# A change to a kernel

A Trainium2 kernel in raw Bass. Each change is traced through the code before it is run; then its result is given, and at the end why.

## The inputs

From the reference program:

~~~python
kernel_name = 'mk_xattn_ffn_d4_seqx_r8_0f51ea'
~~~

The reference program's inputs, by name, type and shape:

~~~text
x: float32 [32, 64, 128]
ctx_1024: float32 [32, 64, 128]
mask_BxS2_bf1: bool [32, 64]
mask_BxSxS2_bk0: bool [32, 64, 64]
L0_xattn_Wq: float32 [128, 128]
L0_xattn_bq: float32 [128]
L0_xattn_Wk: float32 [128, 128]
L0_xattn_bk: float32 [128]
L0_xattn_Wv: float32 [128, 128]
L0_xattn_bv: float32 [128]
L0_xattn_Wo: float32 [128, 128]
L0_xattn_bo: float32 [128]
L0_ffn_w1: float32 [128, 512]
L0_ffn_b1: float32 [512]
L0_ffn_w2: float32 [512, 128]
L0_ffn_b2: float32 [128]
L1_xattn_ln_gamma: float32 [128]
L1_xattn_ln_beta: float32 [128]
L1_xattn_w_q: float32 [128, 1024]
L1_xattn_w_kv: float32 [128, 2048]
L1_xattn_w_out: float32 [1024, 128]
L1_xattn_b_out: float32 [128]
L1_xattn_gate: float32 [1]
L1_ffn_router_w: float32 [128, 14]
L1_ffn_router_b: float32 [14]
L1_ffn_shared_w1: float32 [2, 128, 128]
L1_ffn_shared_b1: float32 [2, 128]
L1_ffn_shared_w2: float32 [2, 128, 128]
L1_ffn_shared_b2: float32 [2, 128]
L1_ffn_routed_w1: float32 [14, 128, 128]
L1_ffn_routed_b1: float32 [14, 128]
L1_ffn_routed_w2: float32 [14, 128, 128]
L1_ffn_routed_b2: float32 [14, 128]
L2_xattn_Wg: float32 [128, 8]
L2_xattn_bg: float32 [8]
L2_xattn_W1: float32 [8, 128, 512]
L2_xattn_b1: float32 [8, 512]
L2_xattn_W2: float32 [8, 512, 128]
L2_xattn_b2: float32 [8, 128]
L2_ffn_w_router: float32 [8, 128]
L2_ffn_w_gate: float32 [8, 352, 128]
L2_ffn_w_up: float32 [8, 352, 128]
L2_ffn_w_down: float32 [8, 128, 352]
L3_xattn_Wq: float32 [128, 128]
L3_xattn_Wk: float32 [128, 128]
L3_xattn_Wv: float32 [128, 128]
L3_xattn_Wo: float32 [128, 128]
L3_ffn_w_gate: float32 [384, 128]
L3_ffn_w_up: float32 [384, 128]
L3_ffn_w_down: float32 [128, 384]
~~~

## The kernel

This version passes the check below. Parts that the changes do not touch are left out, as marked.

~~~python
from contextlib import ExitStack
import concourse.bass as bass
from concourse import mybir
ALU = mybir.AluOpType
ACT = mybir.ActivationFunctionType
F32 = mybir.dt.float32
F32R = mybir.dt.float32r
U8 = mybir.dt.uint8
U32, I32 = mybir.dt.uint32, mybir.dt.int32
AX = mybir.AxisListType.X
P = 128
B, S, D = 32, 64, 128
TOK = B * S
NT = TOK // P
GT = 4
NG = NT // GT
GW = GT * P
H = 16
HP = H // 2
TILE = P
NTILE = 2 * TOK // TILE + 7
NB = NTILE + 1
CH = 8
NCH = 2 * NT // CH
# ... lines 25 to 44 left out
        self.done = None
def tile_of(x, t):
    return x[:, bass.ds(t, 1), :].rearrange("p a d -> p (a d)")
def columns(x, t, n):
# ... lines 49 to 54 stand in the diff
    def __call__(self, n):
        return self.sem, self.base + n
CONTINUED = {"routed_hidden_in_psum": "hidden_in_psum", "routed_hidden": "h_ready", "routed_y_in_psum": "y_in_psum",
             "routed_weights_high": "w_high_ready", "routed_weights_split": "w_split", "routed_combined": "combined",
# ... lines 59 to 63 left out
class Shared:
    def __init__(self, nc, ctx):
        self.nc, self.ctx, self.counted = nc, ctx, {}
    def sb(self, name, shape, dt=F32):
        return self.ctx.enter_context(self.nc.sbuf_tensor(name, shape, dt))
# ... lines 69 to 72 left out
    def counted_semaphore(self, name, total):
        if not total:
            return Signal(None, 0)
        name = CONTINUED.get(name, name)
        sem, base = self.counted.get(name) or (self.sem(name), 0)
        self.counted[name] = (sem, base + total)
        return Signal(sem, base)
class Norm:
    def __init__(self, sh, sb, tag, m, kind="norm"):
        self.st, self.mv = sb(f"{tag}_stats", [P, 2, 6]), sb(f"{tag}_meanvar", [P, 2, 2])
# ... lines 83 to 85 left out
        self.rstd_ready = sh.counted_semaphore(f"{kind}_rstd_ready", NT)
        self.nhalf, self.passed = m.nhalf, m.passed
    def stats(self, dve, x, t, p):
        if past(t, 2):
            dve.wait_ge(*self.rstd_ready(t - 1))
        dve.bn_stats(self.st[:, p, :], x).then_inc(self.stats_chain.sem, 1)
        dve.wait_ge(*self.stats_chain(2 * t + 1))
        apart(dve, self)
        dve.bn_aggr(self.mv[:, p, :], self.st[:, p, :]).then_inc(self.stats_chain.sem, 1)
        dve.wait_ge(*self.stats_chain(2 * t + 2))
        dve.tensor_scalar(self.ve[:, p, :], self.mv[:, p, 1:2], EPS, None, ALU.add).then_inc(self.var_ready.sem, 1)
    def rstd(self, pool, t, p, applied):
# ... lines 98 to 100 left out
        pool.tensor_tensor(self.rs[:, p, :], self.ve[:, p, :], self.nhalf[:, :], ALU.pow).then_inc(self.rstd_ready.sem, 1)
    def apply(self, dve, out, x, t, p):
        dve.wait_ge(*self.rstd_ready(t + 1))
        return dve.tensor_scalar(out, x, self.mv[:, p, 0:1], self.rs[:, p, 0:1], ALU.subtract, ALU.mult)
class NormAll:
    def __init__(self, sh, m, split):
# ... lines 107 to 109 left out
        self.rstd_ready = sh.counted_semaphore("all_rstd_ready", NG)
        self.xn_ready = sh.counted_semaphore("all_xn_ready", NG)
        self.xnT_ps = sh.counted_semaphore("all_xnT_in_psum", NG)
        self.xnT_ready = sh.counted_semaphore("all_xnT_ready", NG)
# ... lines 114 to 117 left out
    def tile_stats(self, dve, t):
        out = self.m.stats[:, bass.ds(t, 1), :].rearrange("p o s -> p (o s)")
        dve.bn_stats(out, tile_of(self.m.X, t)).then_inc(self.seen.sem, 1)
    def stats(self, dve, g, seen=False):
        m = self.m
        ts = slice(g * GT, (g + 1) * GT)
# ... lines 124 to 127 left out
    def aggregate(self, dve, g):
        m = self.m
        ts = slice(g * GT, (g + 1) * GT)
        dve.wait_ge(*self.seen(g * GT + GT))
        for t in range(g * GT, (g + 1) * GT):
            dve.bn_aggr(m.meanvar[:, t, :], m.stats[:, t, :]).then_inc(self.aggregated.sem, 1)
        dve.wait_ge(*self.aggregated(g * GT + GT))
        dve.tensor_scalar(m.vareps[:, ts], m.meanvar[:, ts, 1], EPS, None, ALU.add).then_inc(self.var_ready.sem, 1)
    def rstd(self, pool, g):
        m = self.m
        ts = slice(g * GT, (g + 1) * GT)
        pool.wait_ge(*self.var_ready(g + 1))
        pool.tensor_tensor(m.rstd[:, ts], m.vareps[:, ts], m.nhalf[:, :].broadcast_to([P, GT]),
                           ALU.pow).then_inc(self.rstd_ready.sem, 1)
    def apply(self, dve, g):
        m = self.m
        dve.wait_ge(*self.rstd_ready(g + 1))
        for i in range(GT):
# ... lines 146 to 151 stand in the diff
        if g:
            pe.wait_ge(*self.xnT_ready(g))
        for i in range(GT):
            tr = pe.transpose(self.bank[:, i * P:(i + 1) * P], self.m.xn[:, g * GT + i, :], self.m.ident[:, :])
        tr.then_inc(self.xnT_ps.sem, 1)
    def evacuate(self, act, g):
        act.wait_ge(*self.xnT_ps(g + 1))
        cols = slice(g * GW, (g + 1) * GW)
        if self.split:
            act.activation(self.split[0][:, cols], self.bank, ACT.Copy)
        act.activation(self.m.XNT[:, cols], self.bank, ACT.Copy).then_inc(self.xnT_ready.sem, 1)
    def low_part(self, pool, g):
        pool.wait_ge(*self.xnT_ready(g + 1))
        cols = slice(g * GW, (g + 1) * GW)
        hi, lo = self.split
        pool.tensor_tensor(lo[:, cols], self.m.XNT[:, cols], hi[:, cols], ALU.subtract).then_inc(self.split_ready.sem, 1)
def small_head_attention(sh, m, tag, start, w, bias):
    nc = sh.nc
    dh = D // H
    scale = float(dh) ** -0.5
    L = Layer()
    with ExitStack() as scope:
        def sb(name, shape, dt=F32):
            return scope.enter_context(nc.sbuf_tensor(f"{tag}_{name}", shape, dt))
        norm = Norm(sh, sb, f"{tag}_ln", m)
        xn = sb("xn", [P, 2, P])
# ... lines 178 to 187 left out
        on = sb("on", [P, 2, P])
        oT = sb("oT", [P, 2, P])
    J0, J1 = m.banks[0], m.banks[1]
    pS, pP, pO, J2 = m.wide[0], m.wide[1], m.banks[6], m.banks[7]
    sv = pS.rearrange("p a (h k) -> p (a h) k", k=S)
    signal = sh.counted_semaphore
    vones = signal("vones_set", 5)
    xn_ready, xnT_ready, xnT_ps = signal("xn_ready", NT), signal("xnT_ready", NT), signal("xnT_in_psum", NT)
    L.norm = norm
    q_ps, q_ready = signal("q_in_psum", NT), signal("q_ready", NT)
    k_ps, k_ready, kexp_ready = signal("k_in_psum", NT), signal("k_ready", NT), signal("kexp_ready", NT)
# ... lines 199 to 207 left out
    def tensor(pe):
        m.begin(pe, start)
        pe.wait_ge(*m.weights0)
        def turn_x(t, p):
            pe.wait_ge(*xn_ready(t + 1))
            if past(t, 1):
                pe.wait_ge(*q_ready(t))
            else:
                pe.wait_ge(*k_ready(1))
            pe.transpose(J0[:, 0:P], xn[:, p, :], m.ident[:, :]).then_inc(xnT_ps.sem, 1)
# ... lines 218 to 229 left out
        def keys(t, p):
            if past(t, 1):
                pe.wait_ge(*xnT_ready(t))
            pe.matmul(J0[:, 0:P], w["k"], columns(m.ctxT, t, P), start=True, stop=True).then_inc(k_ps.sem, 1)
# ... lines 234 to 252 left out
        def turn_out(t, p):
# ... lines 254 to 256 left out
            pe.transpose(J2[:, 0:P], on[:, p, :], m.ident[:, :]).then_inc(oT_ps.sem, 1)
        def queries(t, p, last=False):
            pe.wait_ge(*xnT_ready(t + 1))
            if not last:
                pe.wait_ge(*k_ready(t + 2))
            pe.matmul(J0[:, 0:P], w["q"], xnT[:, p, :], start=True, stop=True).then_inc(q_ps.sem, 1)
# ... lines 263 to 297 left out
    def scalar(act):
        m.begin(act, start)
        def evac(dst, src, ready, n, done, bias=None):
            act.wait_ge(*ready(n))
            if bias is None:
                act.activation(dst, src, ACT.Copy).then_inc(done.sem, 1)
            else:
                act.activation(dst, src, ACT.Identity, bias=bias).then_inc(done.sem, 1)
        def values(t, p):
# ... lines 307 to 311 left out
            for u in range(2):
                rows = slice(u * S, (u + 1) * S)
                act.activation(vbd[rows, p, :, u::2, 0:dh], J1[rows, 0:P].rearrange("p (b c d) -> p b c d", b=2, d=dh),
                               ACT.Copy).then_inc(v_ready.sem, 1)
# ... lines 316 to 384 left out
    def vector(dve):
        m.begin(dve, start)
        def step(n, p):
# ... lines 388 to 418 left out
            if live(n):
                if past(n, 2):
                    dve.wait_ge(*xnT_ps(n - 1))
                norm.apply(dve, xn[:, p, :], tile_of(m.X, n), n, p).then_inc(xn_ready.sem, 1)
# ... lines 423 to 430 left out
class AheadOfAttention:
    def __init__(self, sh, m, w, store):
# ... lines 433 to 435 left out
        self.k_ps, self.k_ready = sh.counted_semaphore("k_in_psum", NG), sh.counted_semaphore("k_ready", NG)
# ... lines 437 to 443 left out
    def keep_keys(self, act):
        for g in range(NG):
            act.wait_ge(*self.k_ps(g + 1))
            act.activation(self.kT[:, g * GW:(g + 1) * GW], self.m.banks[2 + g], ACT.Copy).then_inc(self.k_ready.sem, 1)
# ... lines 448 to 462 left out
    def keep_values(self, act):
        for g in range(NG):
            act.wait_ge(*self.v_ps(g + 1))
            act.activation(self.v[:, g * GT:(g + 1) * GT, :, :].rearrange("p t b f -> p (t b f)"), self.m.banks[6 + g % 2],
                           ACT.Copy).then_inc(self.v_ready.sem, 1)
def prepared_attention(sh, m, tag, masks, w, ahead):
    nc = sh.nc
    dh = D // H
    scale = float(dh) ** -0.5
    L = Layer()
    with ExitStack() as scope:
        def sb(name, shape, dt=F32):
            return scope.enter_context(nc.sbuf_tensor(f"{tag}_{name}", shape, dt))
# ... lines 476 to 482 left out
        on = sb("on", [P, 2, P])
        oT = sb("oT", [P, 2, P])
    norm = NormAll(sh, m, None)
    norm.bank = m.banks[5]
    L.norm = norm
    pS, pP, pO, J2 = (m.pair0, m.wide[0]), m.wide[1], m.banks[6], m.banks[7]
    free = m.all_written["E3"]
    signal = sh.counted_semaphore
    vones = signal("vones_set", 5)
    q_ps, q_all = signal("q_in_psum", NG), signal("q_ready", NG)
# ... lines 493 to 500 left out
    def tensor(pe):
        pe.wait_ge(*free)
        pe.wait_ge(*masks)
        def queries(g):
            norm.turn(pe, g)
            pe.wait_ge(*norm.xnT_ready(g + 1))
            if g >= 2:
                pe.wait_ge(*q_all(g - 1))
            pe.matmul(m.banks[6 + g % 2], w["q"], m.XNT[:, g * GW:(g + 1) * GW], start=True, stop=True
                      ).then_inc(q_ps.sem, 1)
# ... lines 511 to 527 left out
        def turn_out(t, p):
# ... lines 529 to 531 left out
            pe.transpose(J2[:, 0:P], on[:, p, :], m.ident[:, :]).then_inc(oT_ps.sem, 1)
# ... lines 533 to 548 left out
        def turn_probs(t, p):
# ... lines 550 to 552 left out
            for c in range(HP):
                tr = pe.transpose(pP[:, c // 4, c % 4 * P:c % 4 * P + P],
                                  prob[:, p, 2 * c:2 * c + 2, :].rearrange("p h k -> p (h k)"), m.ident[:, :])
                if c % 4 == 3:
                    tr.then_inc(probT_ps.sem, 1)
        def step(n, p):
# ... lines 559 to 562 left out
                turn_out(n - 3, q)
            if live(n - 2):
                weigh_values(n - 2, p)
            if live(n - 3):
# ... lines 567 to 573 stand in the diff
        scores(1, 1)
        queries(3)
# ... lines 576 to 586 stand in the diff
            for u in range(2):
                rows = slice(u * S, (u + 1) * S)
                act.activation(vbd[rows, p, :, u::2, 0:dh],
                               ahead.v[rows, bass.ds(t, 1), :, :].rearrange("p o b (c d) -> p (o b) c d", d=dh),
                               ACT.Copy).then_inc(vbd_ready.sem, 1)
        def exps(t, p):
            act.wait_ge(*sub_ready(t + 1))
            pr = prob[:, p].rearrange("p h k -> p (h k)")
            act.activation(pr, pr, ACT.Exp, scale=scale).then_inc(prob_ready.sem, 1)
        def step(n, p):
            q = 1 - p
            if live(n - 3):
                t = n - 3
                act.wait_ge(*oT_ps(t + 1))
                if past(t, 2):
                    act.wait_ge(*out_ps(t - 1))
                act.activation(oT[:, q, :], J2[:, 0:P], ACT.Copy).then_inc(oT_ready.sem, 1)
            if live(n - 1):
                values(n - 1, q)
            if live(n - 1):
                t = n - 1
                if past(t, 2):
                    act.wait_ge(*o_ps(t - 1))
                for half in range(2):
                    act.wait_ge(*probT_ps(2 * t + half + 1))
                    act.activation(probT[:, q, 4 * half:4 * half + 4, :].rearrange("p c q -> p (c q)"), pP[:, half, :],
# ... lines 613 to 623 stand in the diff
        pool.memset(vbd[:, :, :, :, :].rearrange("p a b h d -> p (a b h d)"), 0.0).then_inc(vones.sem, 1)
        for u in range(2):
            for a in range(2):
                pool.wait_ge(*vones(1 + 2 * u + a))
                pool.memset(vbd[u * S:(u + 1) * S, a, :, u::2, dh:dh + 1], 1.0).then_inc(vones.sem, 1)
        pool.wait_ge(*vones(5))
        pool.wait_ge(*ahead.k_ready(NG))
        def spread_keys(t, p):
            if past(t, 2):
                pool.wait_ge(*scores_ready(t - 1))
            for b in range(2):
                kk = ahead.kT[:, bass.ds(t * P + b * S, S)].rearrange("p (o k) -> p o k", o=1)
# ... lines 636 to 639 left out
        def queries(t, p):
            pool.wait_ge(*q_all(t // GT + 1 if isinstance(t, int) and t < LO else NG))
            pool.tensor_copy(qT[:, p, :], columns(m.XNT, t, P)).then_inc(qT_ready.sem, 1)
        def step(n, p):
            if live(n):
                spread_keys(n, p)
                queries(n, p)
        for t in range(2):
            spread_keys(t, t)
        for g in range(3):
            norm.rstd(pool, g)
        for t in range(2):
            queries(t, t)
        norm.rstd(pool, 3)
        pipeline(pool, step, LO, HI, NT, 2)
        for g in range(NG - 1):
# ... lines 656 to 661 stand in the diff
        def step(n, p):
            q = 1 - p
            if live(n - 4):
                t = n - 4
                dve.wait_ge(*out_ps(t + 1))
                xt = tile_of(m.X, t)
# ... lines 668 to 682 left out
            if live(n - 5):
                dve.wait_ge(*x_done(n - 4))
                after.tile_stats(dve, n - 5)
# ... lines 686 to 701 left out
def wide_head_attention(sh, m, tag, start, w):
    nc = sh.nc
    dh = 64
    scale = float(dh) ** -0.5
    L = Layer()
    with ExitStack() as scope:
        def sb(name, shape, dt=F32):
            return scope.enter_context(nc.sbuf_tensor(f"{tag}_{name}", shape, dt))
# ... lines 710 to 712 left out
        xn = sb("xn", [P, 2, P])
# ... lines 714 to 723 left out
        on = sb("on", [P, 2, H * dh])
        oT = sb("oT", [P, 2, HP, P])
        tmp = sb("tmp", [P, 2, P])
    J0, J1 = m.banks[0], m.banks[1]
# ... lines 728 to 734 left out
    signal = sh.counted_semaphore
    x1_ready, xn_ready, xnT_ready, xnT_ps = signal("x1_ready", NT), signal("xn_ready", NT), signal("xnT_ready", NT), signal("xnT_in_psum", NT)
    q_ps, q_ready = signal("q_in_psum", 2 * NT), signal("q_ready", 2 * NT)
    k_ps, k_ready = signal("k_in_psum", 2 * NT), signal("k_ready", 2 * NT)
# ... lines 739 to 750 left out
    def tensor(pe):
# ... lines 752 to 762 left out
        def values(t, p):
            pe.wait_ge(*ctx1_ready(t + 1))
            wv = w["v"].rearrange("p (c u d) -> p c u d", u=2, d=dh)
            for b in range(2):
                if before_end(t, 2):
                    pe.wait_ge(*k_ready(2 * t + b + 5))
# ... lines 769 to 776 left out
        def turn_x(t, p):
            pe.wait_ge(*xn_ready(t + 1))
            if past(t, 2):
                pe.wait_ge(*v_ready(2 * t - 2))
            else:
                pe.wait_ge(*k_ready(2 * t + 2))
            pe.transpose(J0[:, 0:P], xn[:, p, :], m.ident[:, :]).then_inc(xnT_ps.sem, 1)
        def queries(t, p):
            pe.wait_ge(*xnT_ready(t + 1))
            for j in range(2):
                if j == 0:
                    if past(t, 2):
                        pe.wait_ge(*v_ready(2 * t - 3))
                    else:
                        pe.wait_ge(*k_ready(2 * t + 1))
                for c in range(4):
                    cc = 4 * j + c
                    mm = pe.matmul((J1, J0)[j][:, c * P:(c + 1) * P], w["q"][:, cc * P:(cc + 1) * P], xnT[:, p, :],
                                   start=True, stop=True)
                mm.then_inc(q_ps.sem, 1)
        def scores(t, p):
            pe.wait_ge(*q_ready(2 * t + 2))
            pe.wait_ge(*k_ready(2 * t + 2))
# ... lines 800 to 874 left out
    def scalar(act):
        m.begin(act, start)
        def step(n, p):
            q = 1 - p
            if live(n - 1):
# ... lines 880 to 883 left out
                act.activation(xnT[:, q, :], J0[:, 0:P], ACT.Identity, bias=w["beta"],
                               scale=w["gamma"]).then_inc(xnT_ready.sem, 1)
# ... lines 886 to 985 left out
                dve.scalar_tensor_tensor(out=xt, in0=tmp[:, p, :], scalar=w["gate"], in1=xt, op0=ALU.mult,
                                         op1=ALU.add).then_inc(x_done.sem, 1)
# ... lines 988 to 1011 left out
def experts(sh, m, tag, start, spec):
    nc = sh.nc
    E, C, gated, router, ER = spec["E"], spec["C"], spec.get("gated"), spec.get("router"), spec.get("ER", 0)
# ... lines 1015 to 1020 left out
        def sb(name, shape, dt=F32):
            return scope.enter_context(nc.sbuf_tensor(f"{tag}_{name}", shape, dt))
# ... lines 1023 to 1038 left out
    J0, J1 = m.banks[0], m.banks[1]
    norm = NormAll(sh, m, (XH, XL))
    xn, XNT, xn_ready, xnT_ready = m.xn, m.XNT, norm.xn_ready, norm.xnT_ready
    begun, after, beside = spec.get("begun", 0), spec.get("then_norm"), spec.get("beside")
    ring = m.banks[2:6]
    pair = [m.banks[2:4], m.banks[4:6], [J0, J1]]
    Y = [m.banks[6], m.banks[7]]
    signal = sh.counted_semaphore
# ... lines 1047 to 1058 left out
    a_ps, s_ready, h_ready, y_ps, combined = (signal("hidden_in_psum", units * C), signal("silu_ready", units * C if gated else 0), signal("h_ready", units * C),
                                              signal("y_in_psum", units), signal("combined", units))
    L.done = combined(units)
    L.norm = norm
# ... lines 1063 to 1132 left out
    def residual(pool, g):
        pool.wait_ge(*xn_ready(g + 1))
        xg, ng = (x[:, g * GT:(g + 1) * GT, :] for x in (m.X, xn))
# ... lines 1136 to 1143 left out
    norm.route = None
    norm.residual = residual
# ... lines 1146 to 1255 left out
    def scalar(act):
# ... lines 1257 to 1274 left out
        def one(e, p):
            if not gated:
                act.wait_ge(*w_loaded[p](loads(e, p)))
            def first(g):
                u = NG * e + g
                for c in range(C):
# ... lines 1281 to 1287 left out
                    else:
# ... lines 1289 to 1291 left out
                        act.activation(h[:, g % 2, c, :], ring[(C * g + c) % 4], spec["func"],
                                       bias=spec["b1"][:, bass.ds(e * C + c, 1)]).then_inc(h_ready.sem, 1)
# ... lines 1294 to 1351 left out
    def vector(dve):
# ... lines 1353 to 1420 left out
        def one(e, p):
# ... lines 1422 to 1433 left out
            def second(e, p, g):
# ... lines 1435 to 1441 left out
                if not router:
                    xg = m.X[:, g * GT:(g + 1) * GT, :].rearrange("p t d -> p (t d)")
                    dve.tensor_tensor(xg, xg, y_bank(e, g), ALU.add).then_inc(combined.sem, 1)
                    return
                for i in range(GT):
                    t = g * GT + i
                    st = dve.scalar_tensor_tensor(out=m.X[:, t, :], in0=y_bank(e, g)[:, i * P:(i + 1) * P],
# ... lines 1449 to 1464 left out
        def middle():
            if router and spec.get("b2"):
                dve.wait_ge(*combined(NG * (E - 2) - 1))
                for g in range(NG):
                    dve.wait_ge(*b2_ps(g + 1))
                    xg = m.X[:, g * GT:(g + 1) * GT, :].rearrange("p t d -> p (t d)")
# ... lines 1471 to 1475 left out
class Dispatch:
    def __init__(self, sh, m, tag, E, like=None):
        self.m, self.E = m, E
        signal = sh.counted_semaphore
# ... lines 1480 to 1510 left out
        self.exp_in, self.exp_out, self.gate_ready = signal("route_exp_in", 1), signal("route_exp_out", 1), signal("route_gate_ready", 1)
# ... lines 1512 to 1551 left out
    def gate_exps(self, act):
        act.wait_ge(*self.exp_in(1))
        act.activation(self.gate[:, 1, :], self.gate[:, 1, :], ACT.Exp).then_inc(self.exp_out.sem, 1)
    def gates(self, dve):
# ... lines 1556 to 1558 left out
        dve.tensor_tensor(self.gate[:, 1, :], self.gate[:, 1, :], self.gate[:, 0, :], ALU.mult
                          ).then_inc(self.gate_ready.sem, 1)
# ... lines 1561 to 1616 left out
    def table_products(self, pe, bank, j):
        p = j % 2
        pe.wait_ge(*self.ab_ready(j + 1))
        for k in range(CH):
            mm = pe.matmul(bank[:, 0:NB], self.Bm[:, p, k, :], self.A[:, p, k, :], start=j == 0 and k == 0,
                           stop=j == NCH - 1 and k == CH - 1, skip_group_check=True)
        mm.then_inc(self.ab_used.sem, 1)
    def table(self, act, bank):
        act.wait_ge(*self.ab_used(NCH))
        act.activation(self.owner[:, :], bank[:, 0:NB], ACT.Copy).then_inc(self.owner_ready.sem, 1)
# ... lines 1627 to 1637 left out
class NormRows(NormAll):
    def __init__(self, sh, m):
        self.seen = sh.counted_semaphore("all_stats", NT)
        self.aggregated = sh.counted_semaphore("all_aggregated", NT)
        self.var_ready = sh.counted_semaphore("all_var_ready", NG)
# ... lines 1643 to 1648 stand in the diff
    def __init__(self, sh, sb, E, C):
        self.first, self.last = sb("E3_first", [P, E, 2 * C * P]), sb("E3_last", [P, E, C, D])
        self.E, self.C = E, C
        self.zeroed = sh.counted_semaphore("E3_raw_zeroed", 1)
        self.raw_here = [sh.counted_semaphore(f"routed_raw_here{k}", 80 * (E // 2)) for k in range(2)]
        self.in_psum, self.ready = sh.counted_semaphore("routed_w_turned_in_psum", 3 * E), sh.counted_semaphore("routed_w_turned", 3 * E)
    def begin(self, raw, src, bank, ident):
        self.raw, self.src, self.bank, self.ident = raw, src, bank, ident
# ... lines 1657 to 1678 left out
    def keep(self, act, q):
# ... lines 1680 to 1683 left out
        act.activation(dst, self.bank[:, 0:n], ACT.Copy).then_inc(self.ready.sem, 1)
def dispatched_experts(sh, m, tag, start, spec):
    nc = sh.nc
    E, C, gated, disp = spec["E"], spec["C"], spec.get("gated"), spec["dispatch"]
    W1, W2, back, turns = spec["w1"], spec["w2"], spec["back"], spec.get("turns")
    L = Layer()
    with ExitStack() as scope:
        def sb(name, shape, dt=F32):
            return scope.enter_context(nc.sbuf_tensor(f"{tag}_{name}", shape, dt))
        xg, XT = sb("rows", [P, 4, D]), sb("XT", [P, 2, TILE])
# ... lines 1694 to 1697 left out
        if turns:
            turns.begin(sb("raw", [P, 2, 3, 3 * P]), spec["turn_from"], m.banks[5], m.ident[:, :])
    norm = NormAll(sh, m, None) if gated else NormRows(sh, m)
    xn_ready = norm.xn_ready
    T, Y, J1 = m.banks[0:2], m.banks[6:8], m.banks[1]
    rows, yrows = m.rows_dram, m.y_dram
    signal = sh.counted_semaphore
# ... lines 1705 to 1707 left out
    x_here = [signal(f"routed_rows_here{k}", 16 * uses(4, k)) for k in range(4)]
    xT_ps, xT_ready = signal("routed_rows_turned", NTILE), signal("routed_rows_split", NTILE)
    a_ps, h_ready, s_ready = signal("routed_hidden_in_psum", (2 if gated else 1) * NTILE), signal("routed_hidden", NTILE), signal("routed_silu", NTILE if gated else 0)
    w_ready = signal("routed_weights_ready", NTILE)
# ... lines 1712 to 1717 stand in the diff
    L.norm = norm
    m.split_free, m.weights_here = [], []
    def turned_at(n):
        return n - 2 if turns and 0 <= n - 2 < 3 * turns.E else None
    def sync(sp):
        for g in range(NG):
            sp.wait_ge(*xn_ready(g + 1))
            sp.dma_start(rows[g * GW:(g + 1) * GW, :].rearrange("(t p) d -> p t d", p=P),
                         m.xn[:, g * GT:(g + 1) * GT, :]).then_inc(rows_stored.sem, 16)
# ... lines 1727 to 1732 left out
        for g in range(NG):
            for k in range(2):
                at = k * TOK + g * GW
                sp.dma_start(back[:, k, g * GT:(g + 1) * GT, :],
                             yrows[at:at + GW, :].rearrange("(t p) d -> p t d", p=P)).then_inc(y_here[g].sem, 16)
    def tensor(pe):
        if spec.get("late"):
# ... lines 1740 to 1752 stand in the diff
        pe.wait_ge(*disp.expert_ready(1))
        pe.wait_ge(*spec["weights_here"])
        def turn(i):
            pe.wait_ge(*x_here[i % 4](16 * (i // 4 + 1)))
            if i >= 2:
                pe.wait_ge(*xT_ready(i - 1))
            pe.transpose(T[i % 2][:, 0:P], xg[:, i % 4, :], m.ident[:, :]).then_inc(xT_ps.sem, 1)
# ... lines 1760 to 1777 left out
        def second(i):
            p = i % 2
            e = pe.value_load(disp.expert[0:1, i:i + 1], min_val=0, max_val=E - 1)
            pe.wait_ge(*h_ready(i + 1))
            if i >= 2:
                pe.wait_ge(*y_out(i - 1))
            for c in range(C):
                mm = pe.matmul(Y[p][:, 0:P], h[:, p, c, :],
# ... lines 1786 to 1791 stand in the diff
            if i + 1 < NTILE:
                turn(i + 1)
            if i >= 1:
                second(i - 1)
# ... lines 1796 to 1808 stand in the diff
        act.wait_ge(*disp.expert_ready(1))
        def rows_turned(i):
            act.wait_ge(*xT_ps(i + 1))
            if i >= 2:
                act.wait_ge(*a_ps(2 * i - 2))
            act.activation(XT[:, i % 2, :], T[i % 2][:, 0:P], ACT.Copy).then_inc(xT_ready.sem, 1)
        def weights(i):
            e = act.value_load(disp.expert[0:1, i:i + 1], min_val=0, max_val=E - 1)
            if i >= 2:
                act.wait_ge(*a_ps(2 * i - 2))
            act.activation(WE[:, i % 2, :], W1[:, bass.ds(e, 1), :].rearrange("p o f -> p (o f)"), ACT.Copy).then_inc(w_ready.sem, 1)
# ... lines 1820 to 1826 left out
        def hidden(i):
            p = i % 2
            e = act.value_load(disp.expert[0:1, i:i + 1], min_val=0, max_val=E - 1)
# ... lines 1830 to 1832 left out
            for c in range(C):
                ac = act.activation(h[:, p, c, :], m.banks[2 + i % 3][:, c * P:(c + 1) * P], spec["func"],
                                    bias=spec["b1"][:, bass.ds(e * C + c, 1)])
            ac.then_inc(h_ready.sem, 1)
        if gated:
# ... lines 1838 to 1845 left out
                    rows_turned(i + 1)
            disp.gate_exps(act)
        else:
            for i in range(NTILE):
# ... lines 1850 to 1855 stand in the diff
        if gated:
            for j in range(NCH):
                disp.owners(pool, j)
        m.begin(pool, start)
        if turns:
            turns.zero(pool)
        pool.wait_ge(*disp.token_ready(1))
        pool.wait_ge(*rows_stored(16 * NG))
        def fetch(i):
            if i >= 4:
                pool.wait_ge(*xT_ps(i - 3))
            pool.indirect_dma_start(out=xg[:, i % 4, :], out_offset=None, in_=rows[:, :],
                                    in_offset=bass.IndirectOffsetOnAxis(ap=disp.token_of[:, i:i + 1], axis=0)
                                    ).then_inc(x_here[i % 4].sem, 16)
        def send(i):
            pool.wait_ge(*y_out(i + 1))
            if i == 0:
                pool.wait_ge(*disp.place_ready(1))
            pool.indirect_dma_start(out=yrows[:, :], in_=y[:, i % 3, :], in_offset=None,
                                    out_offset=bass.IndirectOffsetOnAxis(ap=disp.place_of[:, i:i + 1], axis=0)
                                    ).then_inc(y_sent[i % 3].sem, 16)
        for i in range(3):
            fetch(i)
        for i in range(NTILE + 2):
            if i + 3 < NTILE:
                fetch(i + 3)
# ... lines 1882 to 1887 stand in the diff
            disp.slots(dve, J1)
            for j in range(NCH):
                disp.places(dve, j)
            disp.experts_of_tiles(dve)
            disp.indices(dve)
        m.begin(dve, start)
        dve.wait_ge(*disp.expert_ready(1))
# ... lines 1895 to 1899 left out
        def weights(i):
            e = dve.value_load(disp.expert[0:1, i:i + 1], min_val=0, max_val=E - 1)
# ... lines 1902 to 1938 left out
                spec["prepare"](dve, i - 4)
        output(NTILE - 1)
        disp.gates(dve)
        dve.wait_ge(*disp.gate_ready(1))
# ... lines 1943 to 1961 stand in the diff
    nc = sh.nc
    C = 3
    K = C * NG
    QMAX = 32767.0
    L = Layer()
    with ExitStack() as scope:
        def sb(name, shape, dt=F32):
            return scope.enter_context(nc.sbuf_tensor(f"{tag}_{name}", shape, dt))
        G, U, SG = (sb(name, [P, K, GW]) for name in ("gate", "up", "sig"))
        am = sb("amax", [P, 5, 2 * K])
        a1, b1 = sb("amax_rows", [P, 5]), sb("amax_all", [P, 5])
        scale, inv = sb("scale", [P, 5]), sb("inv", [P, 5])
        by_gated = sb("gated_scale_by_qmax", [P, 1])
    J0, J1 = m.banks[0], m.banks[1]
    norm = NormAll(sh, m, None)
    L.norm = norm
    xn, XNT, xn_ready, xnT_ready = m.xn, m.XNT, norm.xn_ready, norm.xnT_ready
    signal = sh.counted_semaphore
# ... lines 1980 to 2005 left out
    def tensor(pe):
# ... lines 2007 to 2010 left out
        def spread_max(r):
            pe.wait_ge(*rows_max(r + 1))
            pe.transpose(J0[0:1, 0:P], a1[:, r:r + 1], m.ident[:, :]).then_inc(turned.sem, 1)
            pe.wait_ge(*one_max(r + 1))
            pe.matmul(J1[:, 0:1], m.ones[0:1, :], b1[0:1, r:r + 1], start=True, stop=True).then_inc(spread_ps.sem, 1)
# ... lines 2016 to 2038 left out
    def scalar(act):
        m.begin(act, start)
        for g in range(NG):
            norm.evacuate(act, g)
        def gate_up(g):
            for j in range(2 * C):
                act.wait_ge(*gu_ps(2 * C * g + j + 1))
                apart(act, m)
                act.activation(piece((G, U)[j // C], C * g + j % C), m.banks[2 + j], ACT.Copy).then_inc(gu_here.sem, 1)
        with act.Fori(0, NG) as g:
            gate_up(g)
        def scaled(x, r, done):
            act.activation(x, x, ACT.Identity, bias=m.round[:, 0:1], scale=inv[:, r:r + 1]).then_inc(done.sem, 1)
        act.wait_ge(*inv_set(G_ + 1))
        act.wait_ge(*gu_here(2 * K))
        def gate_pass(n):
            if on(n):
                scaled(piece(G, n), G_, g_a)
            if on(n - 1):
                act.wait_ge(*g_q(n))
                apart(act, m)
                act.activation(piece(SG, n - 1), piece(G, n - 1), ACT.Sigmoid).then_inc(sig.sem, 1)
            if on(n - 2):
                act.wait_ge(*sig(n - 1))
                apart(act, m)
                act.activation(piece(SG, n - 2), piece(SG, n - 2), ACT.Identity, bias=m.round[:, 0:1],
                               scale=65536.0).then_inc(sig_a.sem, 1)
        passes(act, gate_pass, K, 2)
        act.wait_ge(*inv_set(S_ + 1))
        with act.Fori(0, K) as k:
            scaled(piece(G, k), S_, gs_a)
        act.wait_ge(*o_inv(1))
        with act.Fori(0, K) as k:
            scaled(piece(G, k), O_, o_a)
# ... lines 2073 to 2086 left out
    def vector(dve):
        m.begin(dve, start)
        norm.aggregate(dve, NG - 1)
        def greatest_x(g):
            dve.wait_ge(*xn_ready(g + 1))
# ... lines 2092 to 2097 left out
        def find_scale(r, src, seen, count, by=1.0 / QMAX):
# ... lines 2099 to 2103 left out
            dve.tensor_scalar(scale[:, r:r + 1], J1[:, 0:1], by, 1e-12, ALU.mult, ALU.max).then_inc(scale_set.sem, 1)
            dve.wait_ge(*scale_set(r + 1))
            dve.reciprocal(inv[:, r:r + 1], scale[:, r:r + 1]).then_inc(inv_set.sem, 1)
# ... lines 2107 to 2109 left out
        def quantise_x(n):
# ... lines 2111 to 2115 left out
            if not isinstance(n, int) or n >= 1:
                dve.wait_ge(*x_a(n))
                quantise(dve, columns(XNT, n - 1, GW), X_).then_inc(x_q.sem, 1)
# ... lines 2119 to 2149 left out
        dve.tensor_scalar(by_gated[:, :], scale[:, S_:S_ + 1], 1.0 / QMAX, None, ALU.mult).then_inc(by_gated_set.sem, 1)
# ... lines 2151 to 2165 left out
        dve.tensor_tensor(inv[:, O_:O_ + 1], inv[:, O_:O_ + 1], scale[:, S_:S_ + 1], ALU.mult).then_inc(o_inv.sem, 1)
# ... lines 2167 to 2169 left out
        for g in range(NG):
            dve.wait_ge(*y_ps(g + 1))
            xg = m.X[:, g * GT:(g + 1) * GT, :].rearrange("p t d -> p (t d)")
            dve.tensor_tensor(xg, xg, m.banks[2 + g % 2], ALU.add).then_inc(x_done.sem, 1)
    L.tensor, L.scalar, L.gpsimd, L.vector = tensor, scalar, gpsimd, vector
    return L
def late_preparation(sh, m, ins, load):
# ... lines 2177 to 2192 left out
    def vector(dve, n):
# ... lines 2194 to 2200 left out
        if n == 2:
            dve.tensor_scalar(m.hidden_keys[:, :, :], m.valid[:, :, :], -1.0, 1.0, ALU.mult, ALU.add).then_inc(mask_set, 1)
            dve.tensor_scalar(m.hidden_square[:, :], m.ident[:, :], NEG, None, ALU.mult).then_inc(mask_set, 1)
# ... lines 2204 to 2222 left out
    def tensor(pe):
# ... lines 2224 to 2227 left out
        for k in range(3):
            if k >= 1:
                pe.wait_ge(turned, k)
            for c in range(C):
                tr = pe.transpose(m.banks[1 - k % 2][:, c * P:(c + 1) * P], q[:, k, c * P:(c + 1) * P], m.ident[:, :])
            tr.then_inc(turned_ps, 1)
        pe.wait_ge(turned, 4)
    def scalar(act):
        act.wait_ge(turned_ps, 1)
        act.activation(w3[:, :, :].rearrange("p k f -> p (k f)"), m.banks[0], ACT.Copy).then_inc(turned, 1)
        for k in range(3):
            act.wait_ge(turned_ps, k + 2)
            dst = d[:, :] if k == 2 else gu[:, k * C * P:(k + 1) * C * P]
            act.activation(dst, m.banks[1 - k % 2][:, 0:C * P], ACT.Copy).then_inc(turned, 1)
# ... lines 2242 to 2244 left out
def build(nc, ins, out, which=tuple(range(8))):
    ctx = ExitStack()
    with ctx:
        sh = Shared(nc, ctx)
        sb, sem = sh.sb, sh.sem
        class M:
            pass
        m = M()
        m.X = sb("X", [P, NT, D])
        m.ctxT = sb("ctxT", [P, TOK])
        m.xn = sb("xn", [P, NT, P])
# ... lines 2256 to 2261 stand in the diff
        hmask16 = sb("hmask16", [P, H])
        m.hidden_keys, m.hidden_square = sb("hidden_keys", [P, NT, S], F32R), sb("hidden_square", [P, P], F32R)
        m.rowvalid = sb("rowvalid", [P, NT])
        ctx_raw = m.xn
        psum = sh.ps("psum", [P, 8, 512])
        m.banks = [psum[:, i, :] for i in range(8)]
# ... lines 2268 to 2315 left out
        gate_raw, gate = spread("L1gate_raw", ins["L1_xattn_gate"]), sb("L1gate", [P, 1])
        w1["gate"] = gate[:, 0:1]
        gate_ready = sem("gate_ready")
# ... lines 2319 to 2353 left out
        late, qw, masks_set = late_preparation(sh, m, ins, load)
        NLOAD = 16 * len(loads)
# ... lines 2356 to 2379 left out
        m.norm_after, m.stats_after, m.all_written = {}, {}, {}
# ... lines 2381 to 2409 left out
        layers, st = [], start0
        if which[0] != 0:
# ... lines 2412 to 2414 left out
            st = st + [(loaded, NLOAD), (turned, NG + 2)]
        for k in which:
# ... lines 2417 to 2432 left out
            st = [layers[-1].done]
# ... lines 2434 to 2439 left out
        def _(sp):
            ctx_rows, x_rows = (ins[k].rearrange("(t u) s d -> (u s) t d", u=2) for k in ("ctx_1024", "x"))
            for g in range(NG):
                ts = slice(g * GT, (g + 1) * GT)
# ... lines 2444 to 2454 left out
            for g in range(NG):
                ts = slice(g * GT, (g + 1) * GT)
# ... lines 2457 to 2460 left out
        def _(pool):
# ... lines 2462 to 2503 left out
        def _(pe):
# ... lines 2505 to 2524 left out
        def _(act):
# ... lines 2526 to 2542 left out
        def _(dve):
# ... lines 2544 to 2561 left out
def kernel(**inputs):
# ... lines 2563 to 2567 left out
    for name in _INS:
        a = np.ascontiguousarray(inputs[name])
        arrays[f"in_{name}"] = a
        ins[name] = nc.dram_tensor(f"in_{name}", a.shape, mybir.dt.from_np(a.dtype), kind="ExternalInput").ap()
# ... lines 2572 to 2575 left out
~~~

## The check

Each version is built for the chip and then run in the instruction-level simulator with its race detector on. The run must end, and the outputs must be finite and agree with the reference within bounds. A version can fail by a data race, a semaphore race, a deadlock, NaN or inf, wrong values, a read of memory that it has not written, or a refusal by the build. The simulator fills memory that was never written with NaN and refuses most reads of bytes that still belong to an earlier tile.

## Change 1, to the kernel above

~~~diff
--- before.py
+++ after.py
@@ -49,6 +49,9 @@
     return x[:, bass.ds(t * n, n)]
 def apart(eng, m):
     eng.sem_inc(m.passed, 1)
+def idle_products(pe, m, n):
+    for _ in range(n):
+        pe.matmul(m.banks[4], m.ident[:, :], m.ctxT[:, 0:GW], start=True, stop=True)
 class Signal:
     def __init__(self, sem, base):
         self.sem, self.base = sem, base
@@ -146,6 +149,19 @@
             t = g * GT + i
             ap = dve.tensor_scalar(m.xn[:, t, :], m.X[:, t, :], m.meanvar[:, t, 0:1], m.rstd[:, t:t + 1],
                                    ALU.subtract, ALU.mult)
+        ap.then_inc(self.xn_ready.sem, 1)
+    def shift(self, dve, g, shifted):
+        m = self.m
+        ts = slice(g * GT, (g + 1) * GT)
+        dve.wait_ge(*self.rstd_ready(g + 1))
+        dve.scalar_tensor_tensor(out=m.shift[:, ts], in0=m.meanvar[:, ts, 0], scalar=-1.0, in1=m.rstd[:, ts],
+                                 op0=ALU.mult, op1=ALU.mult).then_inc(shifted.sem, 1)
+    def apply_shifted(self, act, g, shifted):
+        m = self.m
+        act.wait_ge(*shifted(g + 1))
+        for t in range(g * GT, (g + 1) * GT):
+            ap = act.activation(m.xn[:, t, :], m.X[:, t, :], ACT.Identity, bias=m.shift[:, t:t + 1],
+                                scale=m.rstd[:, t:t + 1])
         ap.then_inc(self.xn_ready.sem, 1)
     def turn(self, pe, g):
         pe.wait_ge(*self.xn_ready(g + 1))
@@ -567,7 +583,9 @@
                 project(n - 3, q)
             if live(n - 1):
                 turn_probs(n - 1, q)
+        idle_products(pe, m, 11)
         queries(0)
+        idle_products(pe, m, 1)
         queries(1)
         scores(0, 0)
         queries(2)
@@ -576,11 +594,12 @@
         pe.wait_ge(*q_all(NG))
         turn_probs(0, 0)
         pipeline(pe, step, LO, HI, END, 2)
+    def queries_kept(act, g):
+        norm.evacuate(act, g)
+        act.wait_ge(*q_ps(g + 1))
+        act.activation(m.XNT[:, g * GW:(g + 1) * GW], m.banks[6 + g % 2], ACT.Copy).then_inc(q_all.sem, 1)
+    norm.front, norm.group = lambda act: None, queries_kept
     def scalar(act):
-        def queries(g):
-            norm.evacuate(act, g)
-            act.wait_ge(*q_ps(g + 1))
-            act.activation(m.XNT[:, g * GW:(g + 1) * GW], m.banks[6 + g % 2], ACT.Copy).then_inc(q_all.sem, 1)
         def values(t, p):
             if past(t, 2):
                 act.wait_ge(*o_ps(t - 1))
@@ -613,11 +632,9 @@
                                    ACT.Copy).then_inc(probT_ready.sem, 1)
             if live(n):
                 exps(n, p)
-        for g in range(3):
-            queries(g)
         act.wait_ge(*vones(5))
         exps(0, 0)
-        queries(3)
+        queries_kept(act, 3)
         pipeline(act, step, LO, HI, END, 1)
     def gpsimd(pool):
         pool.wait_ge(*free)
@@ -656,6 +673,7 @@
             m.norm_after[tag].rstd(pool, g)
             m.norm_after[tag].apply(pool, g)
     def vector(dve):
+        dve.wait_ge(*norm.xn_ready(NG - 1))
         norm.apply(dve, NG - 1)
         dve.wait_ge(*masks)
         after = m.norm_after[tag]
@@ -1643,6 +1661,8 @@
         self.rstd_ready = sh.counted_semaphore("all_rstd_ready", NG)
         self.xn_ready = sh.counted_semaphore("all_xn_ready", NG)
         self.m, self.route = m, None
+    def evacuate(self, act, g):
+        pass
     def turn(self, pe, g):
         pass
 class TurnedWeights:
@@ -1712,6 +1732,7 @@
     y_ps, y_out = signal("routed_y_in_psum", NTILE), signal("routed_y", NTILE)
     y_sent = [signal(f"routed_y_sent{k}", 16 * uses(3, k)) for k in range(3)]
     y_here = [signal(f"routed_y_here{g}", 32) for g in range(NG)]
+    scaled, shifted = signal("routed_second_scaled", NG), signal("routed_shift", NG - 1)
     taken, combined = signal("routed_first_taken", NT), signal("routed_combined", NG)
     L.done = combined(NG)
     m.all_written[tag] = y_out(NTILE)
@@ -1740,13 +1761,19 @@
             spec["late"].tensor(pe)
         if gated:
             m.ahead.keys(pe)
+            pe.wait_ge(*m.ahead.k_ready(NG))
+            idle_products(pe, m, 6)
             for g in range(NG):
+                idle_products(pe, m, (0, 1, 1, 0)[g])
                 norm.turn(pe, g)
                 pe.wait_ge(*norm.xnT_ready(g + 1))
                 disp.logit_products(pe, J1, m.XNT, spec["wr"], g)
+            idle_products(pe, m, 5)
             disp.rank_products(pe, J1)
             m.ahead.values(pe)
             for j in range(NCH):
+                if j:
+                    idle_products(pe, m, 2)
                 disp.table_products(pe, J1, j)
             pe.wait_ge(*disp.owner_ready(1))
         m.begin(pe, start)
@@ -1786,6 +1813,7 @@
                                W2[:, bass.ds(e, 1), c, :].rearrange("p o d -> p (o d)"),
                                start=c == 0, stop=c == C - 1)
             mm.then_inc(y_ps.sem, 1)
+        idle_products(pe, m, 6 if gated else 12)
         turn(0)
         for i in range(NTILE):
             first(i)
@@ -1796,13 +1824,30 @@
             if turned_at(i) is not None:
                 turns.turn(pe, turned_at(i))
         second(NTILE - 1)
+    def front(act):
+        spec["late"].scalar(act)
+        m.ahead.keep_keys(act)
+    norm.front, norm.group = front, norm.evacuate
+    def combine(act):
+        after = m.norm_after[tag]
+        def scale(g):
+            act.wait_ge(*y_here[g](32))
+            for t in range(g * GT, (g + 1) * GT):
+                ac = act.activation(back[:, 1, t, :], back[:, 1, t, :], ACT.Copy, scale=disp.gate[:, 1, t:t + 1])
+            ac.then_inc(scaled.sem, 1)
+        after.front(act)
+        act.wait_ge(*disp.gate_ready(1))
+        for g in range(3):
+            scale(g)
+        after.apply_shifted(act, 0, shifted)
+        scale(3)
+        after.group(act, 0)
+        for g in range(1, NG - 1):
+            after.apply_shifted(act, g, shifted)
+            after.group(act, g)
     def scalar(act):
-        if spec.get("late"):
-            spec["late"].scalar(act)
         if gated:
-            m.ahead.keep_keys(act)
-            for g in range(NG):
-                norm.evacuate(act, g)
+            norm.evacuate(act, NG - 1)
             m.ahead.keep_values(act)
             disp.table(act, J1)
         m.begin(act, start)
@@ -1850,6 +1895,7 @@
                 hidden(i)
                 if turned_at(i) is not None:
                     turns.keep(act, turned_at(i))
+        combine(act)
     def gpsimd(pool):
         for g in range(NG):
             norm.rstd(pool, g)
@@ -1882,6 +1928,8 @@
             if i >= 2:
                 send(i - 2)
     def vector(dve):
+        if gated:
+            dve.wait_ge(*norm.xn_ready(NG - 1))
         norm.apply(dve, NG - 1)
         if gated:
             disp.choose(dve, J1, None)
@@ -1943,19 +1991,17 @@
         after = m.norm_after[tag]
         for g in range(NG):
             dve.wait_ge(*y_here[g](32))
-            for k in range(2):
-                if k:
-                    dve.wait_ge(*taken(g * GT + GT))
-                for t in range(g * GT, (g + 1) * GT):
-                    st = dve.scalar_tensor_tensor(out=m.X[:, t, :], in0=back[:, k, t, :], scalar=disp.gate[:, k, t:t + 1],
-                                                  in1=m.X[:, t, :], op0=ALU.mult, op1=ALU.add)
-                    if k == 0:
-                        st.then_inc(taken.sem, 1)
-            st.then_inc(combined.sem, 1)
+            for t in range(g * GT, (g + 1) * GT):
+                dve.scalar_tensor_tensor(out=m.X[:, t, :], in0=back[:, 0, t, :], scalar=disp.gate[:, 0, t:t + 1],
+                                         in1=m.X[:, t, :], op0=ALU.mult, op1=ALU.add).then_inc(taken.sem, 1)
+            if g:
+                after.shift(dve, g - 1, shifted)
+            dve.wait_ge(*taken(g * GT + GT))
+            dve.wait_ge(*scaled(g + 1))
+            xg, yg = m.X[:, g * GT:(g + 1) * GT, :], back[:, 1, g * GT:(g + 1) * GT, :]
+            dve.tensor_tensor(xg, xg, yg, ALU.add).then_inc(combined.sem, 1)
             dve.wait_ge(*combined(g + 1))
             after.stats(dve, g)
-            if g:
-                after.apply(dve, g - 1)
     L.tensor, L.scalar, L.gpsimd, L.vector, L.sync = tensor, scalar, gpsimd, vector, sync
     return L
 def quantised_ffn(sh, m, tag, start, w):
@@ -2256,6 +2302,7 @@
         m.XNT = sb("XNT", [P, TOK])
         m.stats, m.meanvar = sb("stats", [P, NT, 6]), sb("meanvar", [P, NT, 2])
         m.vareps, m.rstd = sb("vareps", [P, NT]), sb("rstd", [P, NT])
+        m.shift = sb("norm_shift", [P, NT])
         m.ident = sb("ident", [P, P])
         m.nhalf = sb("nhalf", [P, 1])
         m.hmask = sb("hmask", [P, HP])
~~~

### Trace

1. Hunks in order.
 - `idle_products`: fp32 products of `m.ident` and `m.ctxT[:, 0:GW]` into `m.banks[4]`, with no semaphore.
 - `NormAll.shift` (DVE, writes `m.shift`) and `apply_shifted` (ACT, writes `m.xn`, increments `xn_ready`).
 - `prepared_attention`: 11 and 1 idle products, `queries_kept` hoisted, `norm.front/group` set, and ACT's loop over g = 0..2 removed. DVE gains `xn_ready(NG - 1)`.
 - `NormRows.evacuate` becomes empty.
 - `dispatched_experts`: semaphores `scaled` (4) and `shifted` (3), idle products on PE, and `front` and `combine` on ACT. The evacuations of g = 0..2 leave the gated `scalar`. The DVE combine loop is rewritten.
 - `m.shift`, [128, 16] fp32.

2. Operand legality. The idle product has K = 128, M = 128, N = 512 fp32, which is one 2 KiB bank, the limit the Trainium skill's PSUM page gives for one matmul. `start=True, stop=True` leaves no open group. `ACT.Identity` with AP bias and AP scale already stands in `wide_head_attention`. `ACT.Copy` with `scale=disp.gate[:, 1, t:t + 1]` is a [P,1] fp32 operand with no bias pointer. The ScalarE page allows scale as a per-partition pointer. `shift` runs on DVE with [128,4] inputs and a [128,4] output, all SBUF. The final `tensor_tensor` has [128,4,128] on all three operands. `m.shift` adds 64 bytes per partition.

3. Does bank 4 still hold something unread when idle products overwrite it? In the gated layer, `keep_keys` reads `m.banks[2 + g]`, which is bank 4 at g = 2. `pe.wait_ge(*m.ahead.k_ready(NG))` stands before the first idle product, so all four reads are over. The dispatch phase uses J1 = bank 1, and the kept values use banks 6 and 7. The later products before `turn(0)` come ahead of `first(0)`, whose output `hidden` reads in bank 4 + 0 = 4. Both are PE writes, which land in issue order per the PSUM page.

4. Bank 4 in the non-gated layer: 12 products stand after `m.begin(pe, start)` and the `expert_ready` and `weights_here` waits. Turned weights use bank 5. The body of `m.begin` is left out. The previous layer's `done` is the `start` signal, and a finished layer has had its ring banks read.

5. Bank 4 in attention: idle products follow `pe.wait_ge(*free)`, which is `y_out(NTILE)`. Every y depends on its `h_ready`, so every `hidden` read of bank 4 is over. `norm.bank` is bank 5, and queries use banks 6 and 7. Scores use `pair0` and `wide[0]`. `pP` is `wide[1]`, and its first use, `turn_probs(0, 0)`, is later on PE. The definitions of `wide` and `pair0` are left out. No ACT or DVE read of bank 4 is pending at either product.

6. `m.ctxT` is read by the idle products. Its writers run in the start-up turn, and `ahead.keys` reads it in the gated layer, ahead of its idle products. Whether a later buffer reuses it is not printed; no printed line writes it.

7. Semaphore totals. `taken` now rises once per t: 16, equal to NT. `scaled` rises at g = 0, 1, 2, 3: 4. `shifted` rises in iterations g = 1, 2, 3: 3, equal to NG - 1. `combined` rises 4. `xn_ready` gets three from ACT and one from DVE, 4 in all. Could DVE's increment stand in for ACT's third? `dve.wait_ge(*norm.xn_ready(NG - 1))` precedes `norm.apply(dve, NG - 1)` in both layers that receive this treatment, so the order is fixed.

8. Who may be the `after` of a dispatched layer? It needs `front` and `group`. The turning of weights in the non-gated loop and `m.all_written["E3"]` in attention point to non-gated, gated, prepared attention in that order. Both receivers set the two attributes. The layer list itself is left out. In the non-gated layer DVE has no extra wait, fitting a norm applied wholly by an earlier layer's engine.

9. ACT combine against DVE combine, non-gated into gated, as the first deadlock suspicion. ACT: `front` waits for `turned_ps` and `k_ps` from PE, which gets there after `second(NTILE - 1)`. Then `gate_ready(1)`, scale 0, 1, 2. DVE g = 0: taken 4, `scaled(1)`, combined 1, stats(0). Pool, at the head of the gated `gpsimd`, does rstd(0). DVE g = 1: four firsts, then `shift(0)` waits `rstd_ready(1)`: met. ACT `apply_shifted(0)` waits `shifted(1)`: met, then scale(3). DVE g = 2 needs `scaled(3)`, g = 3 needs `scaled(4)`; neither needs a PE turn of this norm. ACT `group(0)` waits `xnT_ps(1)`, and PE turned group 0 after `xn_ready(1)`. The cycle is absent.

10. Does `front` now close a loop through DVE? DVE's combine depends on it for the first time. If `late.tensor` needed a DVE step issued after the combine, it would hang. `late.vector(dve, n)` has a part number, and `spec["prepare"](dve, i - 4)` is called inside the tile loop, ahead of the combine. The linking lines are left out; the numbering fits a call before. This stays a small residual risk.

11. Gated into attention. Pool waits `free`, sets vones, waits `k_ready(NG)`, spreads keys for t = 0, 1 without waits, then rstd 0, 1, 2. ACT: `gate_exps` was issued before `combine`, so `gate_ready(1)` can come. `apply_shifted(0)`, scale(3), then `queries_kept(0)` waits `xnT_ps(1)` and `q_ps(1)`. PE has passed `free` and `masks` and issues queries(0), 11 idle products earlier. `apply_shifted(1)` and `queries_kept(1)` feed PE queries(1). `apply_shifted(2)` needs only `shifted(3)`, given in DVE's g = 3. PE then does scores(0, 0), needing pool's queries(0, 0), which waits `q_all(1)`: met. PE queries(2) waits `q_all(1)`: met. DVE passes `xn_ready(3)`, applies group 3 after pool's rstd(3), and `exps(0, 0)` then `queries_kept(3)` follow as before.

12. Data hazards in the combine. ACT overwrites `back[:, 1, t]` in place after `y_here[g](32)`, counting both DMAs of 16, so all data landed. DVE reads half 0 meanwhile: disjoint bytes. DVE reads half 1 after `scaled(g + 1)`; the increment sits on the fourth activation, and the PSUM page calls the ScalarE queue strict FIFO. `taken(g * GT + GT)` separates the first X write from the in-place add, and `combined(g + 1)` separates the add from the stats.

13. `apply_shifted` reads X, rstd and shift. `shift` is issued after DVE's wait on `combined(g)`, and it itself waited for rstd, so `shifted` carries all three. Arithmetic: x·rstd + (-mean·rstd) equals (x - mean)·rstd. Reuse of `m.shift` in the second layer: DVE had waited `xn_ready(3)`, after ACT's reads. Old `m.xn` readers in the non-gated layer are the row stores, awaited by pool in `rows_stored(16 * NG)` ahead of every fetched row; in the gated layer they are the same stores and PE's turns.

14. XNT. In attention, `queries_kept` writes XNT after `q_ps`, as PE has read it. Its earlier readers, the gated logit products, precede the dispatch that feeds the whole layer. `combine` reads `disp.gate[:, 1]` only after its final product increments `gate_ready`.

15. Weighing. The riskiest new access is ACT's write of `m.xn` shared with DVE's increment of one semaphore, closed by `dve.wait_ge(*norm.xn_ready(NG - 1))`. Bank 4 is closed by `k_ready(NG)` and `free`. What remains is unprinted: the late preparation on DVE, the life of `ctxT`, and `m.begin`. The forecast is a pass, with a deadlock as the next candidate.

Verdict before the run: it passes the check (chance of passing: 84 in 100).

### Result

The version passed the check. It also gave the right result on a Trainium2 chip.

## Why change 1 passed

A near version failed with a semaphore race:

~~~text
SemaphoreRace: DVE (I-15824) increments semaphore 172:all_xn_ready from 15 to 16 and is not ordered after SP (I-223)'s wait for it >= 14, which can be met by Activation (I-11317) (incremented it to 14) and also by this update: on hardware the wait may pass after either.
~~~

From that version to this one:

~~~diff
--- before.py
+++ after.py
@@ -674,4 +674,5 @@
             m.norm_after[tag].apply(pool, g)
     def vector(dve):
+        dve.wait_ge(*norm.xn_ready(NG - 1))
         norm.apply(dve, NG - 1)
         dve.wait_ge(*masks)
@@ -1771,7 +1772,8 @@
             disp.rank_products(pe, J1)
             m.ahead.values(pe)
-            disp.table_products(pe, J1, 0)
-            idle_products(pe, m, 4)
-            disp.table_products(pe, J1, 1)
+            for j in range(NCH):
+                if j:
+                    idle_products(pe, m, 2)
+                disp.table_products(pe, J1, j)
             pe.wait_ge(*disp.owner_ready(1))
         m.begin(pe, start)
@@ -1927,4 +1929,6 @@
                 send(i - 2)
     def vector(dve):
+        if gated:
+            dve.wait_ge(*norm.xn_ready(NG - 1))
         norm.apply(dve, NG - 1)
         if gated:
~~~

The easiest break is the count of `all_xn_ready`. In the gated layer and prepared attention, Activation's `apply_shifted` now gives the first three increments and DVE's `norm.apply(dve, NG - 1)` the fourth. DVE's apply waits only for `rstd_ready`, which says nothing of Activation's later increments. A plain count cannot tell which group arrived.

The near version lacked `dve.wait_ge(*norm.xn_ready(NG - 1))` in both places. It also issued table products for j = 0 and 1 only, while `NCH` is 2 * 16 / 8 = 4 and `table` waits for `ab_used(NCH)`; that is a separate fault, and it does not touch the semaphore which the message names. Its message has SP waiting for >= 14, met by Activation's increment to 14 or by DVE's update, seen going from 15 to 16. Four increments per norm put those values at base 12, so 14 is group 1. Likely the pair is `sp.wait_ge(*xn_ready(g + 1))` at g = 1 and DVE's apply in the gated layer: an early DVE increment could release the store of group 1 before Activation wrote it. The message names no source line.

With the line, DVE waits for the third increment (15 at that base), which only Activation can complete. All three of its groups are then counted before DVE adds. The added line of prepared attention guards the same pattern there; its separate removal was not run. The rule comes from the message: a wait must not be satisfiable by a different increment that is ordered neither after the wait nor after the increments that the wait counted. In the kernel before the change, DVE's own loop issued `after.apply(dve, g - 1)` ahead of group 3, so one queue made all four increments.

The trace in hindsight. The forecast was right. Step 7 decided it: it asked whether DVE's increment could stand in for Activation's third and closed that with `dve.wait_ge(*norm.xn_ready(NG - 1))`, the line the near version lacks. One remark in step 8 is false by the printed code: the non-gated norm is not applied wholly by an earlier layer's engine, since `norm.apply(dve, NG - 1)` stands outside `if gated:` and gives that norm's fourth increment too. Who gives its first three is not printed. Steps 4, 5, 6, 8 and 10 rested partly on left-out lines: the body of `m.begin`, the definitions of `wide` and `pair0`, later use of `ctxT`, the layer order, and the caller of `late.vector`. The result shows no deadlock through `front` and no harmful clash on bank 4 in the simulator, and the chip run separately gave the right result.

To carry over. When some increments of a shared counting semaphore move from one engine to another, check for every waiter whose count leaves out the last engine's increment that this increment is held behind the waiter's wait or behind the other engine's increments that this wait counts, for example by a wait on the preceding count.
